# A change to a kernel

A Trainium2 kernel in Tile for eight cores. Each change is traced through the code before it is run; then its result is given, and at the end why.

## The inputs

From the reference program:

~~~python
kernel_name = 'mk_early_fusion_d1_tok_img1024_r4_2694e1'
~~~

The reference program's inputs, by name, type and shape, before any split over the cores:

~~~text
x: bfloat16 [8, 128, 128, 3]
txt: bfloat16 [8, 128, 256]
L0_tok_W: bfloat16 [768, 256]
L0_attn_Wq: bfloat16 [256, 256]
L0_attn_gq: bfloat16 [256]
L0_attn_bq: bfloat16 [256]
L0_attn_Wk: bfloat16 [256, 256]
L0_attn_gk: bfloat16 [256]
L0_attn_bk: bfloat16 [256]
L0_attn_Wv: bfloat16 [256, 256]
L0_attn_gv: bfloat16 [256]
L0_attn_bv: bfloat16 [256]
L0_attn_Wp: bfloat16 [256, 256]
L0_attn_bp: bfloat16 [256]
L0_ffn_W_fc: bfloat16 [1024, 256]
L0_ffn_ln_w: bfloat16 [1024]
L0_ffn_ln_b: bfloat16 [1024]
L0_ffn_W_proj: bfloat16 [256, 1024]
~~~

## The kernel

This version passes the check below.

~~~python
import contextlib
from concourse import mybir, masks
BF = mybir.dt.bfloat16
F32 = mybir.dt.float32
ALU = mybir.AluOpType
ACT = mybir.ActivationFunctionType
AX = mybir.AxisListType
ET = mybir.EngineType
B = ("core_a", "core_b", "hbm")
NH = 1024
P = 96
def input_shard_spec():
    return {
        "x": (B, None, None, None),
        "txt": (B, None, None),
        "L0_ffn_W_fc": (B, None),
        "L0_ffn_W_proj": (None, B),
        "L0_ffn_ln_w": (B,),
        "L0_ffn_ln_b": (B,),
    }
def kernel(tc, ins, outs):
    nc = tc.nc
    out = outs[0]
    V, S, G, T, SP = nc.vector, nc.scalar, nc.gpsimd, nc.tensor, nc.sync
    with contextlib.ExitStack() as es:
        sb = es.enter_context(tc.sbuf_pool(name="sb", bufs=1))
        tp = es.enter_context(tc.psum_pool(name="tp", bufs=2))
        mm = es.enter_context(tc.psum_pool(name="mm", bufs=2))
        big = es.enter_context(tc.psum_pool(name="big", bufs=3))
        st = es.enter_context(tc.psum_pool(name="st", bufs=1))
        es.enter_context(tc.manual_schedule(engines={ET.PE, ET.Activation, ET.DVE, ET.Pool, ET.SP}))
        x_sb = sb.tile([128, 512], BF, name="x_sb")
        wt = sb.tile([112, 8, 256], BF, name="wt")
        hA = sb.tile([P, 256], BF, name="hA")
        hB = sb.tile([P, 256], BF, name="hB")
        wn = sb.tile([128, 4, 2, 256], BF, name="wn")
        wfc = sb.tile([128, 256], BF, name="wfc")
        wpj = sb.tile([128, 2, 128], BF, name="wpj")
        vl = sb.tile([32, 128], BF, name="vl")
        vb = sb.tile([32, 128], BF, name="vb")
        bp = sb.tile([P, 256], BF, name="bp")
        junk = sb.tile([128, 256], BF, name="junk")
        eps = sb.tile([128, 1], F32, name="eps")
        V.memset(junk[:], 0.0)
        V.memset(eps[:], 1e-5)
        scr = sb.tile([128, 1], F32, name="scr")
        S.activation(scr[:], eps[:], ACT.Sqrt)
        V.memset(x_sb[:, 0:64], 0.0)
        V.memset(x_sb[:, 448:512], 0.0)
        V.memset(wt[0:16], 0.0)
        V.memset(vl[:], 0.0)
        V.memset(vb[:], 0.0)
        SP.dma_start(out=x_sb[:, 64:448], in_=ins["x"][0].rearrange("p w c -> p (w c)"))
        SP.dma_start(out=wt[16:112], in_=ins["L0_tok_W"].rearrange("(g p) h -> p g h", g=8))
        SP.dma_start(out=hB[:], in_=ins["txt"][0, 32:128])
        SP.dma_start(out=hA[64:96], in_=ins["txt"][0, 0:32])
        SP.dma_start(out=wfc[:], in_=ins["L0_ffn_W_fc"][:, :])
        SP.dma_start(out=wpj[:], in_=ins["L0_ffn_W_proj"].rearrange("(k p) h -> p k h", p=128))
        for i, n in enumerate("qkv"):
            SP.dma_start(out=wn[:, i], in_=ins["L0_attn_W" + n].rearrange("(k p) d -> p k d", p=128))
        for i, n in enumerate(("ffn_ln_w", "ffn_ln_b")):
            SP.dma_start(out=vl[i:i + 1], in_=ins["L0_" + n].rearrange("(k p) -> k p", p=128))
        for i, n in enumerate(("gq", "gk", "gv", "bq", "bk", "bv")):
            SP.dma_start(out=vb[2 * i:2 * i + 2], in_=ins["L0_attn_" + n].rearrange("(k p) -> k p", p=128))
        SP.dma_start(out=wn[:, 3], in_=ins["L0_attn_Wp"].rearrange("(k p) d -> p k d", p=128))
        SP.dma_start(out=bp[:], in_=ins["L0_attn_bp"].rearrange("(o d) -> o d", o=1).broadcast_to([P, 256]))
        ident = sb.tile([128, 128], BF, name="ident")
        masks.make_identity(nc, ident[:])
        stt = st.tile([128, 512], F32, name="st")
        def warm(n):
            for _ in range(n):
                T.matmul(stt[:, 256:512], junk[:, 0:128], junk[:], start=True, stop=True)
        perm = sb.tile([128, 2, 8, 8], BF, name="perm")
        V.tensor_copy(perm[:], ident[:].rearrange("p (i g t) -> p t g i", g=8, t=2))
        xT = sb.tile([128, 9 * 64], BF, name="xT")
        V.memset(xT[:, 512:576], 0.0)
        ones_f = sb.tile([128, 128], F32, name="ones_f")
        V.memset(ones_f[:], 1.0)
        ones_b = sb.tile([128, 1], BF, name="ones_b")
        V.memset(ones_b[:], 1.0)
        flo = sb.tile([128, 1], F32, name="flo")
        V.memset(flo[:], 0.5e-6 / 8)
        mhalf = sb.tile([128, 6], F32, name="mhalf")
        V.memset(mhalf[:], -0.5)
        gs = sb.tile([128, 8, 2], F32, name="gs")
        bs = sb.tile([128, 8, 12], F32, name="bs")
        wg = sb.tile([128, 8, 516], BF, name="wg")
        fg = [sb.tile([P, 8, 256], BF, name="fg%d" % c) for c in range(2)]
        cc_es = contextlib.ExitStack()
        cc = cc_es.enter_context(tc.collective(
            replica_groups=[list(range(8))],
            shared_outs=[gs[:], bs[:], wg[:], fg[0][:], fg[1][:]], sems=5))
        bmask = sb.tile([128, 2, 128], BF, name="bmask")
        G.memset(bmask[:], 0.25)
        bm3 = bmask[:].rearrange("p a (j e) -> p a j e", e=16)
        G.affine_select(out=bm3, in_=bm3, pattern=[[0, 2], [-16, 8], [0, 16]], compare_op=ALU.is_ge, fill=0.0,
                        base=0, channel_multiplier=1)
        G.affine_select(out=bm3, in_=bm3, pattern=[[0, 2], [16, 8], [0, 16]], compare_op=ALU.is_ge, fill=0.0,
                        base=15, channel_multiplier=-1)
        xnT = sb.tile([128, 2, 2 * P], BF, name="xnT")
        s6 = sb.tile([P, 4, 6], F32, name="s6")
        mv = sb.tile([P, 4, 2], F32, name="mv")
        rs = sb.tile([P, 4], F32, name="rs")
        sd = sb.tile([P, 4], F32, name="sd")
        xn = sb.tile([P, 4, 256], BF, name="xn")
        def ln_scale(i):
            V.bn_aggr(mv[:, i], s6[:, i])
            S.activation(sd[:, i:i + 1], mv[:, i, 1:2], ACT.Sqrt, bias=eps[:P])
            V.reciprocal(rs[:, i:i + 1], sd[:, i:i + 1])
        def ln_apply(src, i):
            V.tensor_scalar(xn[:, i], src, mv[:, i, 0:1], rs[:, i:i + 1], op0=ALU.subtract, op1=ALU.mult)
        def ln_T(p, i):
            for k in range(2):
                T.transpose(p[:, k], xn[:, i, k * 128:(k + 1) * 128], ident[:P, :P])
        warm(9)
        for t in range(2):
            p = tp.tile([128, 8, 64], F32, name="tp")
            pv = p[:].rearrange("c g (i j) -> c g i j", j=8)
            for j in range(8):
                c0 = 64 + 48 * j - (16, 64)[t]
                T.matmul(pv[:, :, :, j], x_sb[:, c0:c0 + 128], perm[:, t], start=True, stop=True)
            sl = slice(64 * t, 64 * t + 64)
            for h in range(2):
                (V.tensor_copy if t == 0 else S.copy)(
                    xT[sl, 256 * h:256 * h + 256], p[sl, 4 * h:4 * h + 4].rearrange("c g k -> c (g k)"))
        warm(3)
        hp = mm.tile([P, 256], F32, name="mm")
        for g in range(8):
            T.matmul(hp[:], xT[0:112, g * 64:g * 64 + P], wt[:, g], start=(g == 0), stop=(g == 7))
        V.bn_stats(s6[:, 1], hB[:])
        ln_scale(1)
        ln_apply(hB[:], 1)
        V.bn_stats(s6[64:96, 0], hA[64:96])
        pB = mm.tile([128, 2, P], BF, name="mm")
        ln_T(pB, 1)
        gl = sb.tile([128, 2], F32, name="gl")
        ab = sb.tile([128, 256], BF, name="ab")
        S.activation(ab[:], wfc[:], ACT.Abs, accum_out=gl[:, 0:1])
        S.activation(ab[:], wpj[:].rearrange("p k h -> p (k h)"), ACT.Abs, accum_out=gl[:, 1:2])
        cc.remote_dma_broadcast_einops(gs[:], gl[:], remote_sem=cc.sems[0], repeat="R p f -> S p R f")
        cc.wait_inc(cc.sems[0], 16, acquire=[gs[:]])
        wT = sb.tile([128, 4, 2, 256], BF, name="wT")
        def w_T(w, pool, name, copy):
            p = pool.tile([128, 2, 256], BF, name=name)
            for k in range(2):
                for eb in range(2):
                    T.transpose(p[:, k, eb * 128:(eb + 1) * 128],
                                wn[:, w, eb, k * 128:(k + 1) * 128], ident[:])
            return lambda: copy(wT[:, w], p[:])
        ev_q = w_T(0, tp, "tp", S.copy)
        ev_k = w_T(1, tp, "tp", S.copy)
        ev_v = w_T(2, big, "big", V.tensor_copy)
        qkv = [big.tile([128, 2, 2 * P], F32, name="big") for _ in range(3)]
        bst = sb.tile([128, 4, 2, 6], F32, name="bst")
        bl = sb.tile([128, 12], F32, name="bl")
        def qkv_mm(w, eb, c):
            for k in range(2):
                T.matmul(qkv[w][:, eb, c * P:(c + 1) * P], wT[:, w, k, eb * 128:(eb + 1) * 128],
                         xnT[:, k, c * P:(c + 1) * P], start=(k == 0), stop=(k == 1))
        def qkv_st(j, c):
            V.bn_stats(bst[:, j, c], qkv[j // 2][:, j % 2, c * P:(c + 1) * P])
        ev_q()
        V.bn_stats(s6[0:64, 0], hp[0:64])
        V.bn_aggr(mv[:, 0], s6[:, 0])
        S.activation(sd[:, 0:1], mv[:, 0, 1:2], ACT.Sqrt, bias=eps[:P])
        S.copy(hA[0:64], hp[0:64])
        ev_k()
        V.tensor_copy(xnT[:, :, P:2 * P], pB[:])
        V.reciprocal(rs[:, 0:1], sd[:, 0:1])
        qkv_mm(0, 0, 1)
        qkv_mm(0, 1, 1)
        qkv_st(0, 1)
        ln_apply(hA[:], 0)
        ev_v()
        pA = mm.tile([128, 2, P], BF, name="mm")
        ln_T(pA, 0)
        V.tensor_copy(xnT[:, :, 0:P], pA[:])
        T.matmul(stt[:, 0:16], ones_f[:], gs[:].rearrange("p r f -> p (r f)"), start=True, stop=True)
        qkv_mm(1, 0, 1)
        qkv_mm(1, 1, 1)
        qkv_mm(2, 0, 1)
        qkv_mm(2, 1, 1)
        for j in (1, 2, 3):
            qkv_st(j, 1)
        th = sb.tile([128, 2, 8], F32, name="th")
        tpos = sb.tile([128, 2], F32, name="tpos")
        tneg = sb.tile([128, 2], F32, name="tneg")
        for i in range(2):
            S.activation(th[:, i], stt[:, 0:16].rearrange("p (r f) -> p f r", f=2)[:, i], ACT.Identity,
                         scale=0.5 / (256 * NH), bias=flo[:], accum_out=tpos[:, i:i + 1])
        S.mul(tneg[:], tpos[:], -1.0)
        for w, eb in ((2, 0), (0, 0), (1, 0), (2, 1), (0, 1), (1, 1)):
            qkv_mm(w, eb, 0)
        sq = sb.tile([128, 4, 2 * P], BF, name="sq")
        for eb in range(2):
            S.activation(sq[:, 2 * eb], qkv[2][:, eb], ACT.Identity, scale=1.0 / 48, accum_out=bl[:, 4 + eb:5 + eb])
            S.activation(sq[:, 2 * eb + 1], qkv[2][:, eb], ACT.Square, scale=48.0 ** -0.5,
                         accum_out=bl[:, 10 + eb:11 + eb])
        S.activation(scr[:], eps[:], ACT.Sigmoid)
        for j in (0, 2, 1, 3):
            qkv_st(j, 0)
        bview = bst[:].rearrange("p j c (h t) -> p t (j c h)", t=3)
        e2 = sb.tile([128, 16], F32, name="e2")
        V.tensor_mul(e2[:], bview[:, 1], bview[:, 1])
        V.tensor_reduce(bl[:, 0:4], bview[:, 1].rearrange("p (j q) -> p j q", q=4), axis=AX.X, op=ALU.add)
        V.scalar_tensor_tensor(e2[:], bview[:, 2], 1.0 / 48, e2[:], op0=ALU.mult, op1=ALU.add)
        V.tensor_reduce(bl[:, 6:10], e2[:].rearrange("p (j q) -> p j q", q=4), axis=AX.X, op=ALU.add)
        cc.remote_dma_broadcast_einops(bs[:], bl[:], remote_sem=cc.sems[1], repeat="R p f -> S p R f")
        cc.wait_inc(cc.sems[1], 16, acquire=[bs[:]])
        vp = tp.tile([128, 2, 32], BF, name="tp")
        T.transpose(vp[:, 0], vl[:], ident[:32, :32])
        T.transpose(vp[:, 1], vb[:], ident[:32, :32])
        w_T(3, tp, "tp", S.copy)()
        py = [mm.tile([P, 256], F32, name="mm") for _ in range(2)]
        for c, h in enumerate((hA, hB)):
            T.matmul(py[c][:], ident[:P, :P], h[:], start=True, stop=False)
            T.matmul(py[c][:], ident[:P, :P], bp[:], start=False, stop=False)
        lnv = sb.tile([128, 2], F32, name="lnv")
        V.tensor_scalar(lnv[:, 0:1], vp[:, 0, 0:1], NH ** 0.5, None, op0=ALU.mult)
        lnvb = sb.tile([128, 2], BF, name="lnvb")
        V.tensor_copy(lnvb[:, 0:1], lnv[:, 0:1])
        V.tensor_copy(lnvb[:, 1:2], vp[:, 0, 1:2])
        qn = sb.tile([128, 2, 256], BF, name="qn")
        qb = sb.tile([128, 2, 256], BF, name="qb")
        ws = (wfc[:], wpj[:].rearrange("p k h -> p (k h)"))
        def q_lo(i):
            V.tensor_scalar(qb[:, i], ws[i], tneg[:, i:i + 1], None, op0=ALU.is_lt)
        def q_hi(i):
            V.scalar_tensor_tensor(qn[:, i], ws[i], tpos[:, i:i + 1], qb[:, i], op0=ALU.is_gt, op1=ALU.subtract)
        q_lo(0)
        q_lo(1)
        q_hi(0)
        q_hi(1)
        warm(3)
        gm = sb.tile([128, 2, 6], F32, name="gm")
        V.tensor_scalar(gm[:, 0], vp[:, 1, 0:6], 4.0 * 32 ** 0.5, None, op0=ALU.mult)
        b4 = sb.tile([128, 6], F32, name="b4")
        V.tensor_scalar(b4[:], vp[:, 1, 6:12], 4.0, -4.0, op0=ALU.mult, op1=ALU.add)
        qp = [tp.tile([128, 2, 128], BF, name="tp") for _ in range(2)]
        def q_T(i):
            for k in range(2):
                T.transpose(qp[i][:, k], qn[:, i, k * 128:(k + 1) * 128], ident[:])
        qT = sb.tile([128, 516], BF, name="qT")
        qpT = sb.tile([128, 256], BF, name="qpT")
        q_T(0)
        S.copy(qT[:, 0:256], qp[0][:].rearrange("p a b -> p (a b)"))
        q_T(1)
        qps = qp[1][:].rearrange("p a b -> p (a b)")
        S.copy(qpT[:], qps)
        S.activation(qT[:, 256:512], qps, ACT.Copy, scale=lnv[:, 0:1])
        for k in range(2):
            T.matmul(stt[:, 16 + 2 * k:18 + 2 * k], qpT[:, k * 128:(k + 1) * 128], lnvb[:], start=True, stop=True)
        S.copy(qT[:, 512:516], stt[:, 16:20])
        bsum = sb.tile([128, 2, 6], F32, name="bsum")
        for i in range(2):
            V.tensor_reduce(bsum[:, i], bs[:, :, 6 * i:6 * i + 6].rearrange("p r b -> p b r"), axis=AX.X, op=ALU.add)
        bv = sb.tile([128, 6], F32, name="bv")
        V.scalar_tensor_tensor(bv[:], bsum[:, 0], 1.0 / 32, bsum[:, 0], op0=ALU.mult, op1=ALU.mult)
        V.tensor_sub(bv[:], bsum[:, 1], bv[:])
        V.tensor_scalar(bv[:], bv[:], 0.0, 32e-5, op0=ALU.max, op1=ALU.add)
        br = sb.tile([128, 6], F32, name="br")
        for js in (slice(4, 6), slice(0, 4)):
            G.tensor_tensor(br[:, js], bv[:, js], mhalf[:, js], op=ALU.pow)
        V.scalar_tensor_tensor(gm[:, 1], bsum[:, 0], 1.0 / 32, gm[:, 0], op0=ALU.mult, op1=ALU.mult)
        sc = sb.tile([128, 2, 6], F32, name="sc")
        bi = sb.tile([128, 6], F32, name="bi")
        def coef(js, n):
            V.tensor_mul(sc[:, :, js], gm[:, :, js], br[:, js].unsqueeze(1).broadcast_to([128, 2, n]))
            V.tensor_sub(bi[:, js], b4[:, js], sc[:, 1, js])
        coef(slice(4, 6), 2)
        cc.remote_dma_broadcast_einops(wg[:], qT[:], remote_sem=cc.sems[2], repeat="R p f -> S p R f")
        cc.wait_inc(cc.sems[2], 16, acquire=[wg[:]])
        coef(slice(0, 4), 4)
        vT = sb.tile([128, 2, 2 * P], BF, name="vT")
        qs = sb.tile([128, 2, 2 * P], BF, name="qs")
        ks = sb.tile([128, 2, 2 * P], BF, name="ks")
        vs = sb.tile([P, 2, 2, 128], BF, name="vs")
        vv = sb.tile([128, 2, 128], BF, name="vv")
        M = sb.tile([128, 2, 256], BF, name="M")
        qk = sb.tile([128, 2, 2 * P], BF, name="qk")
        def sig(d, w, eb):
            j = 2 * w + eb
            S.activation(d[:, eb], qkv[w][:, eb], ACT.Sigmoid, bias=bi[:, j:j + 1], scale=sc[:, 0, j:j + 1])
        warm(5)
        pt = [tp.tile([P, 2, 128], BF, name="tp") for _ in range(2)]
        pm = []
        for eb in range(2):
            sig(vT, 2, eb)
            for c in range(2):
                T.transpose(pt[eb][:, c], vT[:, eb, c * P:(c + 1) * P], ident[:])
            V.tensor_copy(vs[:, eb], pt[eb][:])
        for eb in range(2):
            sig(qs, 0, eb)
            sig(ks, 1, eb)
        for eb in range(2):
            for c in range(2):
                T.matmul(stt[:, 128 * eb:128 * eb + 128], vs[:, eb, c], vs[:, eb, c], start=(c == 0), stop=(c == 1))
            V.tensor_mul(vv[:, eb], stt[:, 128 * eb:128 * eb + 128], bmask[:, eb])
        for eb in range(2):
            pm.append(tp.tile([128, 256], F32, name="tp"))
            T.matmul(pm[eb][:], vv[:, eb], wT[:, 3, eb], start=True, stop=True)
            if eb == 0:
                V.tensor_copy(M[:, 0], pm[0][:])
                V.tensor_mul(qk[:, 0], qs[:, 0], ks[:, 0])
                V.tensor_mul(qk[:, 1], qs[:, 1], ks[:, 1])
            else:
                S.copy(M[:, 1], pm[1][:])
        for eb in range(2):
            for c in range(2):
                T.matmul(py[c][:], qk[:, eb, c * P:(c + 1) * P], M[:, eb], start=False, stop=(eb == 1))
        S.activation(scr[:], eps[:], ACT.Sqrt)
        warm(2)
        x2T = sb.tile([128, 2, 2 * P], BF, name="x2T")
        ubf = sb.tile([128, 4], F32, name="ubf")
        ubc = sb.tile([128, 2, 4], BF, name="ubc")
        V.bn_stats(s6[:, 2], py[0][:])
        V.bn_aggr(mv[:, 2], s6[:, 2])
        S.activation(sd[:, 2:3], mv[:, 2, 1:2], ACT.Sqrt, bias=eps[:P])
        V.bn_stats(s6[:, 3], py[1][:])
        V.reciprocal(rs[:, 2:3], sd[:, 2:3])
        V.bn_aggr(mv[:, 3], s6[:, 3])
        S.activation(sd[:, 3:4], mv[:, 3, 1:2], ACT.Sqrt, bias=eps[:P])
        ln_apply(py[0][:], 2)
        V.reciprocal(rs[:, 3:4], sd[:, 3:4])
        S.activation(scr[:], eps[:], ACT.Gelu)
        V.tensor_reduce(ubf[:], wg[:, :, 512:516].rearrange("p r f -> p f r"), axis=AX.X, op=ALU.add)
        G.tensor_copy(ubc[:, 0], ubf[:])
        G.tensor_sub(ubc[:, 1], ubf[:], ubc[:, 0])
        ln_apply(py[1][:], 3)
        warm(4)
        p2 = [tp.tile([128, 2, P], BF, name="tp") for _ in range(2)]
        for c in range(2):
            ln_T(p2[c], 2 + c)
            V.tensor_copy(x2T[:, :, c * P:(c + 1) * P], p2[c][:])
        hb = sb.tile([P, 2, 256], F32, name="hb")
        g = sb.tile([128, 8, 2 * P], BF, name="g")
        g2 = sb.tile([128, 8, 2 * P], BF, name="g2")
        pg = []
        pu = tp.tile([P, 4, 128], F32, name="tp")
        def rows():
            for q, s_ in enumerate((0, 2, 1, 3)):
                for i in range(2):
                    T.matmul(pu[:, q], ubc[:, i, s_:s_ + 1].broadcast_to([128, P]), ident[:],
                             start=(i == 0), stop=(i == 1))
        def ffn1(c):
            cs = slice(c * P, (c + 1) * P)
            for j4 in range(2):
                pf = big.tile([128, 4, P], F32, name="big")
                for i in range(4):
                    for k in range(2):
                        T.matmul(pf[:, i], wg[:, 4 * j4 + i, k * 128:(k + 1) * 128], x2T[:, k, cs],
                                 start=(k == 0), stop=(k == 1))
                js = slice(4 * j4, 4 * j4 + 4)
                S.activation(g[:, js, cs], pf[:], ACT.Gelu)
        def squares(c):
            cs = slice(c * P, (c + 1) * P)
            for j4 in range(2):
                js = slice(4 * j4, 4 * j4 + 4)
                V.tensor_mul(g2[:, js, cs], g[:, js, cs], g[:, js, cs])
        ss = []
        def ffn_stats(c):
            cs = slice(c * P, (c + 1) * P)
            ss.append((tp, big)[c].tile([P, 2], F32, name=("tp", "big")[c]))
            for f, src in enumerate((g, g2)):
                for j in range(8):
                    T.matmul(ss[c][:, f:f + 1], src[:, j, cs], ones_b[:], start=(j == 0), stop=(j == 7))
        def ffn2(c):
            cs = slice(c * P, (c + 1) * P)
            pg.append(mm.tile([P, 256], F32, name="mm"))
            for j in range(8):
                T.matmul(pg[c][:], g[:, j, cs], wg[:, j, 256:512], start=(j == 0), stop=(j == 7))
        mg = sb.tile([P, 2], F32, name="mg")
        vg = sb.tile([P, 2], F32, name="vg")
        rg = sb.tile([P, 2], F32, name="rg")
        f1 = sb.tile([P, 2, 256], F32, name="f1")
        f2 = sb.tile([P, 2, 256], BF, name="f2")
        def ffn_var(c):
            c1 = slice(c, c + 1)
            V.tensor_scalar(mg[:, c1], ss[c][:, 0:1], -1.0 / NH, None, op0=ALU.mult)
            V.tensor_scalar(vg[:, c1], ss[c][:, 0:1], mg[:, c1], ss[c][:, 1:2], op0=ALU.mult, op1=ALU.add)
            V.tensor_scalar(vg[:, c1], vg[:, c1], 0.0, NH * 1e-5, op0=ALU.max, op1=ALU.add)
            G.tensor_tensor(rg[:, c1], vg[:, c1], mhalf[:P, c1], op=ALU.pow)
        def ffn_f1(c):
            V.scalar_tensor_tensor(f1[:, c], ub[:, 0:256], mg[:, c:c + 1], pg[c][:],
                                   op0=ALU.mult, op1=ALU.add)
        def ffn_out(c):
            V.scalar_tensor_tensor(f2[:, c], f1[:, c], rg[:, c:c + 1], hb[:, c], op0=ALU.mult, op1=ALU.add)
            cc.remote_dma_broadcast_einops(fg[c][:], f2[:, c], remote_sem=cc.sems[3 + c], repeat="R p f -> S p R f")
            cc.wait_inc(cc.sems[3 + c], 16, acquire=[fg[c][:]])
        rows()
        ub = sb.tile([P, 512], F32, name="ub")
        S.copy(ub[:], pu[:].rearrange("p a b -> p (a b)"))
        ffn1(0)
        ffn1(1)
        for c in range(2):
            V.tensor_add(hb[:, c], py[c][:], ub[:, 256:512])
        squares(0)
        squares(1)
        ffn_stats(0)
        ffn2(0)
        ffn_var(0)
        ffn_stats(1)
        ffn2(1)
        ffn_f1(0)
        ffn_out(0)
        ffn_var(1)
        ffn_f1(1)
        ffn_out(1)
        cc_es.close()
        for c in range(2):
            SP.dma_start(out=out[:, c * P:(c + 1) * P, :].rearrange("r p f -> p r f"), in_=fg[c][:])
~~~

## The check

Each version is built for the chip and then run in the instruction-level simulator with its race detector on. The run must end, and the outputs must be finite and agree with the reference within bounds. A version can fail by a data race, a semaphore race, a deadlock, NaN or inf, wrong values, a read of memory that it has not written, or a refusal by the build. The simulator fills memory that was never written with NaN and refuses most reads of bytes that still belong to an earlier tile. Tile gives a tile its slot at its first write; tiles of one tag take their slots in the order in which the code first writes them, while other ready work may be reordered; a deadlock over slots is found when the kernel is built.

## Change 1, to the kernel above

~~~diff
--- before.py
+++ after.py
@@ -84,12 +84,14 @@
         V.memset(mhalf[:], -0.5)
         gs = sb.tile([128, 8, 2], F32, name="gs")
         bs = sb.tile([128, 8, 12], F32, name="bs")
-        wg = sb.tile([128, 8, 516], BF, name="wg")
+        wg = sb.tile([128, 8, 518], BF, name="wg")
         fg = [sb.tile([P, 8, 256], BF, name="fg%d" % c) for c in range(2)]
         cc_es = contextlib.ExitStack()
         cc = cc_es.enter_context(tc.collective(
             replica_groups=[list(range(8))],
             shared_outs=[gs[:], bs[:], wg[:], fg[0][:], fg[1][:]], sems=5))
+        qT = sb.tile([128, 518], BF, name="qT")
+        G.memset(qT[:, 512:518], 1.0)
         bmask = sb.tile([128, 2, 128], BF, name="bmask")
         G.memset(bmask[:], 0.25)
         bm3 = bmask[:].rearrange("p a (j e) -> p a j e", e=16)
@@ -159,28 +161,26 @@
                          xnT[:, k, c * P:(c + 1) * P], start=(k == 0), stop=(k == 1))
         def qkv_st(j, c):
             V.bn_stats(bst[:, j, c], qkv[j // 2][:, j % 2, c * P:(c + 1) * P])
-        ev_q()
         V.bn_stats(s6[0:64, 0], hp[0:64])
         V.bn_aggr(mv[:, 0], s6[:, 0])
         S.activation(sd[:, 0:1], mv[:, 0, 1:2], ACT.Sqrt, bias=eps[:P])
         S.copy(hA[0:64], hp[0:64])
+        ev_q()
         ev_k()
         V.tensor_copy(xnT[:, :, P:2 * P], pB[:])
         V.reciprocal(rs[:, 0:1], sd[:, 0:1])
         qkv_mm(0, 0, 1)
         qkv_mm(0, 1, 1)
-        qkv_st(0, 1)
         ln_apply(hA[:], 0)
         ev_v()
         pA = mm.tile([128, 2, P], BF, name="mm")
         ln_T(pA, 0)
         V.tensor_copy(xnT[:, :, 0:P], pA[:])
         T.matmul(stt[:, 0:16], ones_f[:], gs[:].rearrange("p r f -> p (r f)"), start=True, stop=True)
-        qkv_mm(1, 0, 1)
-        qkv_mm(1, 1, 1)
-        qkv_mm(2, 0, 1)
-        qkv_mm(2, 1, 1)
-        for j in (1, 2, 3):
+        for w, eb, c in ((2, 0, 1), (2, 1, 1), (2, 0, 0), (2, 1, 0), (1, 0, 1), (1, 1, 1),
+                         (0, 0, 0), (0, 1, 0), (1, 0, 0), (1, 1, 0)):
+            qkv_mm(w, eb, c)
+        for j in range(4):
             qkv_st(j, 1)
         th = sb.tile([128, 2, 8], F32, name="th")
         tpos = sb.tile([128, 2], F32, name="tpos")
@@ -189,15 +189,12 @@
             S.activation(th[:, i], stt[:, 0:16].rearrange("p (r f) -> p f r", f=2)[:, i], ACT.Identity,
                          scale=0.5 / (256 * NH), bias=flo[:], accum_out=tpos[:, i:i + 1])
         S.mul(tneg[:], tpos[:], -1.0)
-        for w, eb in ((2, 0), (0, 0), (1, 0), (2, 1), (0, 1), (1, 1)):
-            qkv_mm(w, eb, 0)
         sq = sb.tile([128, 4, 2 * P], BF, name="sq")
         for eb in range(2):
             S.activation(sq[:, 2 * eb], qkv[2][:, eb], ACT.Identity, scale=1.0 / 48, accum_out=bl[:, 4 + eb:5 + eb])
             S.activation(sq[:, 2 * eb + 1], qkv[2][:, eb], ACT.Square, scale=48.0 ** -0.5,
                          accum_out=bl[:, 10 + eb:11 + eb])
-        S.activation(scr[:], eps[:], ACT.Sigmoid)
-        for j in (0, 2, 1, 3):
+        for j in range(4):
             qkv_st(j, 0)
         bview = bst[:].rearrange("p j c (h t) -> p t (j c h)", t=3)
         e2 = sb.tile([128, 16], F32, name="e2")
@@ -210,16 +207,21 @@
         vp = tp.tile([128, 2, 32], BF, name="tp")
         T.transpose(vp[:, 0], vl[:], ident[:32, :32])
         T.transpose(vp[:, 1], vb[:], ident[:32, :32])
-        w_T(3, tp, "tp", S.copy)()
+        ev_p = w_T(3, tp, "tp", V.tensor_copy)
         py = [mm.tile([P, 256], F32, name="mm") for _ in range(2)]
         for c, h in enumerate((hA, hB)):
             T.matmul(py[c][:], ident[:P, :P], h[:], start=True, stop=False)
             T.matmul(py[c][:], ident[:P, :P], bp[:], start=False, stop=False)
-        lnv = sb.tile([128, 2], F32, name="lnv")
-        V.tensor_scalar(lnv[:, 0:1], vp[:, 0, 0:1], NH ** 0.5, None, op0=ALU.mult)
+        lnv = sb.tile([128, 1], F32, name="lnv")
         lnvb = sb.tile([128, 2], BF, name="lnvb")
-        V.tensor_copy(lnvb[:, 0:1], lnv[:, 0:1])
-        V.tensor_copy(lnvb[:, 1:2], vp[:, 0, 1:2])
+        gm = sb.tile([128, 2, 6], F32, name="gm")
+        b4 = sb.tile([128, 6], F32, name="b4")
+        S.mul(lnv[:], vp[:, 0, 0:1], NH ** 0.5)
+        S.mul(lnvb[:, 0:1], vp[:, 0, 0:1], NH ** 0.5)
+        S.copy(lnvb[:, 1:2], vp[:, 0, 1:2])
+        S.mul(gm[:, 0], vp[:, 1, 0:6], 4.0 * 32 ** 0.5)
+        S.activation(b4[:], vp[:, 1, 6:12], ACT.Copy, scale=4.0, bias=-4.0)
+        S.activation(scr[:], eps[:], ACT.Sigmoid)
         qn = sb.tile([128, 2, 256], BF, name="qn")
         qb = sb.tile([128, 2, 256], BF, name="qb")
         ws = (wfc[:], wpj[:].rearrange("p k h -> p (k h)"))
@@ -230,27 +232,11 @@
         q_lo(0)
         q_lo(1)
         q_hi(0)
-        q_hi(1)
-        warm(3)
-        gm = sb.tile([128, 2, 6], F32, name="gm")
-        V.tensor_scalar(gm[:, 0], vp[:, 1, 0:6], 4.0 * 32 ** 0.5, None, op0=ALU.mult)
-        b4 = sb.tile([128, 6], F32, name="b4")
-        V.tensor_scalar(b4[:], vp[:, 1, 6:12], 4.0, -4.0, op0=ALU.mult, op1=ALU.add)
+        warm(8)
         qp = [tp.tile([128, 2, 128], BF, name="tp") for _ in range(2)]
         def q_T(i):
             for k in range(2):
                 T.transpose(qp[i][:, k], qn[:, i, k * 128:(k + 1) * 128], ident[:])
-        qT = sb.tile([128, 516], BF, name="qT")
-        qpT = sb.tile([128, 256], BF, name="qpT")
-        q_T(0)
-        S.copy(qT[:, 0:256], qp[0][:].rearrange("p a b -> p (a b)"))
-        q_T(1)
-        qps = qp[1][:].rearrange("p a b -> p (a b)")
-        S.copy(qpT[:], qps)
-        S.activation(qT[:, 256:512], qps, ACT.Copy, scale=lnv[:, 0:1])
-        for k in range(2):
-            T.matmul(stt[:, 16 + 2 * k:18 + 2 * k], qpT[:, k * 128:(k + 1) * 128], lnvb[:], start=True, stop=True)
-        S.copy(qT[:, 512:516], stt[:, 16:20])
         bsum = sb.tile([128, 2, 6], F32, name="bsum")
         for i in range(2):
             V.tensor_reduce(bsum[:, i], bs[:, :, 6 * i:6 * i + 6].rearrange("p r b -> p b r"), axis=AX.X, op=ALU.add)
@@ -262,6 +248,20 @@
         for js in (slice(4, 6), slice(0, 4)):
             G.tensor_tensor(br[:, js], bv[:, js], mhalf[:, js], op=ALU.pow)
         V.scalar_tensor_tensor(gm[:, 1], bsum[:, 0], 1.0 / 32, gm[:, 0], op0=ALU.mult, op1=ALU.mult)
+        q_hi(1)
+        ev_p()
+        qpT = sb.tile([128, 256], BF, name="qpT")
+        q_T(0)
+        S.copy(qT[:, 0:256], qp[0][:].rearrange("p a b -> p (a b)"))
+        warm(4)
+        q_T(1)
+        qps = qp[1][:].rearrange("p a b -> p (a b)")
+        S.copy(qpT[:], qps)
+        S.activation(qT[:, 256:512], qps, ACT.Copy, scale=lnv[:])
+        for k in range(2):
+            T.matmul(stt[:, 16 + 2 * k:18 + 2 * k], qpT[:, k * 128:(k + 1) * 128], lnvb[:], start=True, stop=True)
+        S.copy(qT[:, 513:517], stt[:, 16:20])
+        warm(2)
         sc = sb.tile([128, 2, 6], F32, name="sc")
         bi = sb.tile([128, 6], F32, name="bi")
         def coef(js, n):
@@ -281,7 +281,6 @@
         def sig(d, w, eb):
             j = 2 * w + eb
             S.activation(d[:, eb], qkv[w][:, eb], ACT.Sigmoid, bias=bi[:, j:j + 1], scale=sc[:, 0, j:j + 1])
-        warm(5)
         pt = [tp.tile([P, 2, 128], BF, name="tp") for _ in range(2)]
         pm = []
         for eb in range(2):
@@ -296,12 +295,13 @@
             for c in range(2):
                 T.matmul(stt[:, 128 * eb:128 * eb + 128], vs[:, eb, c], vs[:, eb, c], start=(c == 0), stop=(c == 1))
             V.tensor_mul(vv[:, eb], stt[:, 128 * eb:128 * eb + 128], bmask[:, eb])
+            if eb == 0:
+                V.tensor_mul(qk[:, 0], qs[:, 0], ks[:, 0])
         for eb in range(2):
             pm.append(tp.tile([128, 256], F32, name="tp"))
             T.matmul(pm[eb][:], vv[:, eb], wT[:, 3, eb], start=True, stop=True)
             if eb == 0:
                 V.tensor_copy(M[:, 0], pm[0][:])
-                V.tensor_mul(qk[:, 0], qs[:, 0], ks[:, 0])
                 V.tensor_mul(qk[:, 1], qs[:, 1], ks[:, 1])
             else:
                 S.copy(M[:, 1], pm[1][:])
@@ -309,7 +309,6 @@
             for c in range(2):
                 T.matmul(py[c][:], qk[:, eb, c * P:(c + 1) * P], M[:, eb], start=False, stop=(eb == 1))
         S.activation(scr[:], eps[:], ACT.Sqrt)
-        warm(2)
         x2T = sb.tile([128, 2, 2 * P], BF, name="x2T")
         ubf = sb.tile([128, 4], F32, name="ubf")
         ubc = sb.tile([128, 2, 4], BF, name="ubc")
@@ -320,18 +319,21 @@
         V.reciprocal(rs[:, 2:3], sd[:, 2:3])
         V.bn_aggr(mv[:, 3], s6[:, 3])
         S.activation(sd[:, 3:4], mv[:, 3, 1:2], ACT.Sqrt, bias=eps[:P])
+        V.tensor_reduce(ubf[:], wg[:, :, 513:517].rearrange("p r f -> p f r"), axis=AX.X, op=ALU.add)
+        G.tensor_copy(ubc[:, 0], ubf[:])
+        G.tensor_sub(ubc[:, 1], ubf[:], ubc[:, 0])
         ln_apply(py[0][:], 2)
         V.reciprocal(rs[:, 3:4], sd[:, 3:4])
         S.activation(scr[:], eps[:], ACT.Gelu)
-        V.tensor_reduce(ubf[:], wg[:, :, 512:516].rearrange("p r f -> p f r"), axis=AX.X, op=ALU.add)
-        G.tensor_copy(ubc[:, 0], ubf[:])
-        G.tensor_sub(ubc[:, 1], ubf[:], ubc[:, 0])
-        ln_apply(py[1][:], 3)
-        warm(4)
+        warm(7)
+        def half(k):
+            ks_ = slice(128 * k, 128 * k + 128)
+            V.tensor_scalar(xn[:, 3, ks_], py[1][:, ks_], mv[:, 3, 0:1], rs[:, 3:4], op0=ALU.subtract, op1=ALU.mult)
+        half(0)
         p2 = [tp.tile([128, 2, P], BF, name="tp") for _ in range(2)]
-        for c in range(2):
-            ln_T(p2[c], 2 + c)
-            V.tensor_copy(x2T[:, :, c * P:(c + 1) * P], p2[c][:])
+        ln_T(p2[0], 2)
+        V.tensor_copy(x2T[:, :, 0:P], p2[0][:])
+        half(1)
         hb = sb.tile([P, 2, 256], F32, name="hb")
         g = sb.tile([128, 8, 2 * P], BF, name="g")
         g2 = sb.tile([128, 8, 2 * P], BF, name="g2")
@@ -342,9 +344,9 @@
                 for i in range(2):
                     T.matmul(pu[:, q], ubc[:, i, s_:s_ + 1].broadcast_to([128, P]), ident[:],
                              start=(i == 0), stop=(i == 1))
-        def ffn1(c):
+        def ffn1(c, j4):
             cs = slice(c * P, (c + 1) * P)
-            for j4 in range(2):
+            if True:
                 pf = big.tile([128, 4, P], F32, name="big")
                 for i in range(4):
                     for k in range(2):
@@ -360,15 +362,14 @@
         ss = []
         def ffn_stats(c):
             cs = slice(c * P, (c + 1) * P)
-            ss.append((tp, big)[c].tile([P, 2], F32, name=("tp", "big")[c]))
-            for f, src in enumerate((g, g2)):
-                for j in range(8):
-                    T.matmul(ss[c][:, f:f + 1], src[:, j, cs], ones_b[:], start=(j == 0), stop=(j == 7))
+            ss.append((tp, big)[c].tile([P, 1], F32, name=("tp", "big")[c]))
+            for j in range(8):
+                T.matmul(ss[c][:], g2[:, j, cs], ones_b[:], start=(j == 0), stop=(j == 7))
         def ffn2(c):
             cs = slice(c * P, (c + 1) * P)
-            pg.append(mm.tile([P, 256], F32, name="mm"))
+            pg.append(mm.tile([P, 257], F32, name="mm"))
             for j in range(8):
-                T.matmul(pg[c][:], g[:, j, cs], wg[:, j, 256:512], start=(j == 0), stop=(j == 7))
+                T.matmul(pg[c][:], g[:, j, cs], wg[:, j, 256:513], start=(j == 0), stop=(j == 7))
         mg = sb.tile([P, 2], F32, name="mg")
         vg = sb.tile([P, 2], F32, name="vg")
         rg = sb.tile([P, 2], F32, name="rg")
@@ -376,32 +377,36 @@
         f2 = sb.tile([P, 2, 256], BF, name="f2")
         def ffn_var(c):
             c1 = slice(c, c + 1)
-            V.tensor_scalar(mg[:, c1], ss[c][:, 0:1], -1.0 / NH, None, op0=ALU.mult)
-            V.tensor_scalar(vg[:, c1], ss[c][:, 0:1], mg[:, c1], ss[c][:, 1:2], op0=ALU.mult, op1=ALU.add)
+            V.tensor_scalar(mg[:, c1], pg[c][:, 256:257], -1.0 / NH, None, op0=ALU.mult)
+            V.tensor_scalar(vg[:, c1], pg[c][:, 256:257], mg[:, c1], ss[c][:], op0=ALU.mult, op1=ALU.add)
             V.tensor_scalar(vg[:, c1], vg[:, c1], 0.0, NH * 1e-5, op0=ALU.max, op1=ALU.add)
             G.tensor_tensor(rg[:, c1], vg[:, c1], mhalf[:P, c1], op=ALU.pow)
         def ffn_f1(c):
-            V.scalar_tensor_tensor(f1[:, c], ub[:, 0:256], mg[:, c:c + 1], pg[c][:],
+            V.scalar_tensor_tensor(f1[:, c], ub[:, 0:256], mg[:, c:c + 1], pg[c][:, 0:256],
                                    op0=ALU.mult, op1=ALU.add)
         def ffn_out(c):
             V.scalar_tensor_tensor(f2[:, c], f1[:, c], rg[:, c:c + 1], hb[:, c], op0=ALU.mult, op1=ALU.add)
             cc.remote_dma_broadcast_einops(fg[c][:], f2[:, c], remote_sem=cc.sems[3 + c], repeat="R p f -> S p R f")
             cc.wait_inc(cc.sems[3 + c], 16, acquire=[fg[c][:]])
+        ffn1(0, 0)
+        ln_T(p2[1], 3)
+        V.tensor_copy(x2T[:, :, P:2 * P], p2[1][:])
+        ffn1(0, 1)
         rows()
         ub = sb.tile([P, 512], F32, name="ub")
         S.copy(ub[:], pu[:].rearrange("p a b -> p (a b)"))
-        ffn1(0)
-        ffn1(1)
+        ffn1(1, 0)
+        ffn1(1, 1)
+        squares(0)
         for c in range(2):
             V.tensor_add(hb[:, c], py[c][:], ub[:, 256:512])
-        squares(0)
         squares(1)
+        ffn2(0)
         ffn_stats(0)
-        ffn2(0)
         ffn_var(0)
+        ffn_f1(0)
+        ffn2(1)
         ffn_stats(1)
-        ffn2(1)
-        ffn_f1(0)
         ffn_out(0)
         ffn_var(1)
         ffn_f1(1)
~~~

### Trace

1. Hunks in diff order.
   - `wg` and `qT` go from 516 to 518 columns. `qT` is created early and Pool sets `qT[:, 512:518]` to 1.0.
   - `ev_q()` moves behind `S.copy(hA[0:64], hp[0:64])`. `qkv_st(0, 1)` moves later, and all remaining `qkv_mm` run in one loop with `qkv[2]` first (tag big).
   - The c=0 matmul loop and the early Sigmoid preload are removed; stats run in order j=0..3.
   - `w_T(3)` becomes deferred `ev_p` on Vector (tag tp). `lnv`, `lnvb`, `gm[:, 0]`, `b4` move to ScalarE reads of `vp`.
   - `q_hi(1)`, `ev_p`, `q_T` and the copies into `qT` move behind the `bsum`/`br` work. Warm counts change (bank `stt`).
   - `qk[:, 0]` moves ahead of `vv[:, 1]`.
   - `ubf` reads `513:517` and moves earlier. The second `ln_apply` splits into `half(0)`, `half(1)`.
   - `ffn1` takes `j4`, and `p2[1]` is written after `ffn1(0, 0)`.
   - `ss` shrinks to one column, `pg` grows to 257, and the sum of g comes from column 256.

2. Are all 518 columns of `qT` written before the broadcast? `S.copy(qT[:, 0:256]`, the Copy activation into `256:512`, and `S.copy(qT[:, 513:517]` cover 0–511 and 513–516. The memset covers 512 and 517, and its overlap with 513–516 is a tracked write-after-write between Pool and ScalarE. `wg[:]` is 518 wide, so source and destination agree at 1036 bytes per row, a multiple of 4. SBUF growth is 32 + 4 bytes per partition, less what `lnv` loses. No byte is left unwritten.

3. Do the readers of `wg` match the new columns? `ffn1` reads 0:256, `ffn2` reads `256:513`, which is 257 columns, and `ubf` reads 513:517, the four columns of `stt[:, 16:20]`. Column 512 is 1.0 on every partition and core, so `pg[c][:, 256]` accumulates g over 8 j × 128 partitions = 1024 = NH values. That is the sum formerly made with `ones_b`. 257 fp32 are 1028 bytes, within the 2 KiB bank that the Trainium skill's PSUM page gives one matmul. `f1` reads only `pg[c][:, 0:256]`, so its shape agrees with `ub[:, 0:256]`.

4. Is `ffn_var` legal? In the second `V.tensor_scalar` the tensor input is `pg` in PSUM, while `mg` (SBUF) and `ss[c][:]` (PSUM) are pointer scalars, both F32. The PSUM page limits tensor inputs from PSUM to one and does not count pointer scalars. The value is S·(−S/NH) + Q, as before.

5. Early section. The ScalarE queue is now sqrt of `mv[:, 0, 1:2]`, copy of `hp`, `ev_q`, `ev_k`. Can the PE wait in a circle? The transposes for `ev_q`, `ev_k`, `ev_v` are already queued after `hp`'s matmuls; the tp slots of `ev_q` and `ev_k` need the copies of the two `p` tiles, which are earlier on Vector and ScalarE. The sqrt needs `bn_aggr`, which needs `hp` only. `qkv_mm(0, ...)` then waits for `wT[:, 0]` from `ev_q`. The chain runs one way.

6. Tag big, three slots: first writes are the `ev_v` tile, `qkv[0]`, then `qkv[2]` and `qkv[1]`. The new order hands slots by first write: `qkv[2]` takes the third slot and `qkv[1]` needs the `ev_v` tile released. Vector issues `ev_v` before `pA`'s copy, and nothing ahead of it waits for the loop. `wT[:, 2]` is complete before `qkv_mm(2, 0, 1)` by that tracked write.
   The loop: trip 1 is (2,0,1) into columns 96:192 of half 0; the middle trip (1,0,1); the last (1,1,0). With `qkv_mm(0,0,1)` and `(0,1,1)` ahead, that is all 12 combinations. Each is a two-matmul group finished before the next starts in its bank, so a start clears bits but no open sum. c=0 trips read `xnT[:, :, 0:P]`, written by Vector just before.

7. Statistics: `qkv_st(j, 1)` for j=0..3 and `qkv_st(j, 0)` for j=0..3 fill all eight `bst` pieces before `bview` is read. Vector's j=0 read waits for bank writes already queued on PE. No gap remains.

8. Tag tp around the deferral. First writes: ..., `ev_q`, `ev_k`, `vp`, w3, `qp[0]`, `qp[1]`. `vp` needs `ev_q`'s tile, w3 needs `ev_k`'s, both early ScalarE copies. `qp[0]` needs `vp` released by five ScalarE reads, which stand ahead of `S.copy(qT[:, 0:256]`. `qp[1]` needs w3 released by `ev_p()`, which sits on Vector after `q_hi(1)`. Does Vector wait on `q_T` before `ev_p`? Its items are `q_lo`, `q_hi(0)`, `bsum`, `bv`, `gm[:, 1]`, `q_hi(1)`; none reads `qp`. `bsum` waits on sems[1], whose broadcast needs `bl` alone. The third broadcast comes later on all cores, so no circle across cores arises.

9. The new ScalarE operands: `vp` is bf16 PSUM read, allowed for any dtype at element alignment; outputs are SBUF. `S.activation(b4[:], vp[:, 1, 6:12], ACT.Copy, scale=4.0, bias=-4.0)` yields 4b−4 by func(scale·in+bias). The ScalarE page lists immediate scale and bias. Whether the builder handles a bias with Copy specially is not printed, but the documented formula gives the old value. `gm[:, 0]` is written before Vector's `gm[:, 1]`; `b4` before `coef`. `lnvb` rounds the same fp32 product to bf16.

10. `stt`: `warm(8)`, `warm(4)` write 256:512, then the two matmuls write 16:20, then ScalarE copies, then `warm(2)`. Could a warm collide with that copy? It is one tile in one bank, and Tile serializes two engines on the bank. Starting a complete group there leaves the data of 16:20 intact.

11. Attention: Vector order is vs copies, `vv[:, 0]`, `qk[:, 0]`, `vv[:, 1]`. `qk[:, 0]` needs `qs[:, 0]`, `ks[:, 0]`, ScalarE sigmoids whose inputs (`qkv`, `sc`, `bi`) are complete. `pm[0]` follows on PE with `wT[:, 3]` from `ev_p`. It closes.

12. Second LN: `half(0)` and `half(1)` cover columns 0:128 and 128:256 of `xn[:, 3]`, using `rs[:, 3:4]` from the preceding reciprocal; `ln_T(p2[1], 3)` waits for both. Vector's `ubf` now stands before `ln_apply(py[0][:], 2)` and waits for `wg`, already broadcast, with nothing in that wait depending on LN.

13. Last tiles. tp: `p2[0]`, `p2[1]`, `pu`, `ss[0]`. `pu` needs `p2[0]`'s copy; `ss[0]` needs `p2[1]`'s copy; both precede on Vector. big: four `pf`, then `ss[1]`; the fourth `pf` needs the first Gelu. ScalarE runs Gelu(0,0), Gelu(0,1), `ub`, Gelu(1,0), Gelu(1,1), the same order as PE writes. mm: `pg[0]`, `pg[1]` replace `py[0]`, `py[1]`, last read by the `hb` adds. Those stand before `ffn_var(0)` on Vector and need only `ub`; `squares(0)` ahead needs Gelus that are independent of `pg`. `ffn_f1(0)` ahead of `ffn_out(0)` changes no value.

14. Weighing: no fault appears on any schedule. The riskiest new access is column 512 of `wg` as a ones column, closed by `G.memset(qT[:, 512:518], 1.0)`; the Copy bias is the only other small doubt. The version is expected to build, run and agree with the reference.

Verdict before the run: it passes the check (chance of passing: 90 in 100).

### Result

The version passed the check.

## Why change 1 passed

A near version read memory that it had not written, or went out of bounds:

~~~text
concourse.bass_interp.WorkerFailure: Worker process crashed during simulation: 2 (exit code 1), 3 (exit code 1), 4 (exit code 1), 7 (exit code 1), 8 (exit code 1)
Worker 2 raised RuntimeError: Attempt to read data for sbuf tensor qT_383 (id: 57) accessed memory that's partially uninitialized
(The other workers' errors are in this exception's `raised`, and on stderr.)
~~~

From that version to this one:

~~~diff
--- before.py
+++ after.py
@@ -91,4 +91,6 @@
             replica_groups=[list(range(8))],
             shared_outs=[gs[:], bs[:], wg[:], fg[0][:], fg[1][:]], sems=5))
+        qT = sb.tile([128, 518], BF, name="qT")
+        G.memset(qT[:, 512:518], 1.0)
         bmask = sb.tile([128, 2, 128], BF, name="bmask")
         G.memset(bmask[:], 0.25)
@@ -249,7 +251,5 @@
         q_hi(1)
         ev_p()
-        qT = sb.tile([128, 518], BF, name="qT")
         qpT = sb.tile([128, 256], BF, name="qpT")
-        G.memset(qT[:, 512:513], 1.0)
         q_T(0)
         S.copy(qT[:, 0:256], qp[0][:].rearrange("p a b -> p (a b)"))
~~~

The change widens `qT` and `wg` to 518 columns, and `cc.remote_dma_broadcast_einops(wg[:], qT[:], ...)` sends the whole row. ScalarE fills 0 to 511 and 513 to 516 (`S.copy(qT[:, 513:517], stt[:, 16:20])`); that leaves 512, the ones column, and 517, which pads the row and which no compute instruction reads. This version sets both with `G.memset(qT[:, 512:518], 1.0)`.

The near version wrote `G.memset(qT[:, 512:513], 1.0)`, so column 517 had no writer. Its run stopped with "Attempt to read data for sbuf tensor qT_383 (id: 57) accessed memory that's partially uninitialized". The message names the tensor, not the column or the instruction; the reader is the broadcast, since no other instruction in the code reads `qT`. The rule comes from the stated check and the message: a transfer reads every byte of its source, wanted or not.

The memset also covers 513 to 516, which ScalarE overwrites later. The memset stands first in the code, and Tile orders the two overlapping writes, so the column sums survive. The earlier place of the `qT` tile is not what the message concerns; a version with only the wider memset at the old place is not shown.

On a chip. No chip run of this version is shown, and a pass in the simulator leaves that open.

The trace in hindsight. The forecast was right. Step 2 decided it: it listed the writers of all 518 columns, found 512 and 517 left to the memset, and named the overlap with 513 to 516 as an ordered write after write. Step 6 says "`qkv[2]` takes the third slot and `qkv[1]` needs the `ev_v` tile released"; this recounts correctly, as the `ev_v` tile and `qkv[0]` are written before it. Step 3's 8 × 128 = 1024 and 257 × 4 = 1028 bytes hold. Step 5 is too narrow where it says that `bn_aggr` "needs `hp` only": `V.bn_aggr(mv[:, 0], s6[:, 0])` also reads rows 64 to 95 of `s6[:, 0]`, which `V.bn_stats(s6[64:96, 0], hA[64:96])` writes from the text rows; that write stands earlier on Vector and waits only for a load, so the chain still runs one way. Step 9 left open how the builder treats `bias=-4.0` with `ACT.Copy`; the pass settles that it builds and gives agreeing values in the simulator. The final weighing named column 512 as the riskiest, while the near version's gap was column 517.

To carry over. When a tile that is sent whole is widened for padding, list the writer of every column of the source, including padding that no later instruction uses.
